# A change to a kernel

A Trainium2 kernel in Tile for eight cores. Each change is traced through the code before it is run; then its result is given, and at the end why.

## The inputs

From the reference program:

~~~python
kernel_name = 'mk_seq_postln_d2_jaxref_r4_5e042b'
~~~

The reference program's inputs, by name, type and shape, before any split over the cores:

~~~text
L0_attn_x: bfloat16 [8, 512, 256]
L0_attn_Wq: bfloat16 [256, 256]
L0_attn_bq: bfloat16 [256]
L0_attn_Wk: bfloat16 [256, 256]
L0_attn_bk: bfloat16 [256]
L0_attn_Wv: bfloat16 [256, 256]
L0_attn_bv: bfloat16 [256]
L0_attn_Wo: bfloat16 [256, 256]
L0_attn_bo: bfloat16 [256]
L0_attn_gamma: bfloat16 [256]
L0_attn_beta: bfloat16 [256]
L0_ffn_weight: bfloat16 [256, 256]
L1_attn_Wq: bfloat16 [256, 256]
L1_attn_Wkv: bfloat16 [128, 256]
L1_attn_Wproj: bfloat16 [256, 256]
L1_ffn_q_w: bfloat16 [1024, 256]
L1_ffn_k_w: bfloat16 [1024, 256]
L1_ffn_v_w: bfloat16 [64, 256, 128]
L1_ffn_o_w: bfloat16 [64, 128, 256]
L1_ffn_sel_v_w: bfloat16 [64, 256]
L1_ffn_sel_o_w: bfloat16 [64, 256]
L1_ffn_route_scale: bfloat16 [1]
~~~

## The kernel

This version passes the check below. Parts that the changes do not touch are left out, as marked.

~~~python
import heapq
import math
from contextlib import ExitStack as _Stack
import ml_dtypes
import numpy as np
from concourse import mybir
BF = mybir.dt.bfloat16
F32 = mybir.dt.float32
ALU = mybir.AluOpType
ACT = mybir.ActivationFunctionType
AX = mybir.AxisListType
NT = 4
CORES = ("core_a", "core_b", "hbm")
def input_shard_spec():
    return {"L0_attn_x": (CORES, None, None)}
def _const_tables():
    ident = np.eye(128, dtype=np.float32)
    p = np.arange(128)
    masks = (p[:, None] // 16 == np.arange(8)[None, :]).astype(np.float32)
    theta = 1.0 / 10000.0 ** (np.arange(0, 16, 2, dtype=np.float32) / 16)
    fr = np.arange(512, dtype=np.float32)[:, None] * theta[None, :]
    cos = np.concatenate([np.cos(fr), np.cos(fr)], axis=1)
    sin = np.concatenate([-np.sin(fr), np.sin(fr)], axis=1)
    cs = np.concatenate([cos, sin], axis=1).reshape(NT, 128, 32).transpose(1, 0, 2).reshape(128, NT * 32)
    return np.concatenate([ident, masks, cs], axis=1).astype(ml_dtypes.bfloat16)
class _Plan:
    def __init__(self):
        self.free = {}
        self.begin(0.0)
    def begin(self, t):
        self.cur, self.end, self.last, self.top = t, {}, None, t
    def op(self, eng, dur):
        t = self.cur + (0.15 if self.last not in (None, eng) else 0.0)
        t = max(t, self.free.get(eng, 0.0)) + dur
        self.free[eng] = self.end[eng] = self.cur = t
        self.last = eng
        self.top = max(self.top, t)
class _Eng:
    def __init__(self, plan, eng, name):
        self._p, self._e, self._n = plan, eng, name
        self._rows = 128
    def _cost(self, m, a, k):
        aps = [v for v in list(a) + list(k.values()) if hasattr(v, "shape") and hasattr(v, "dtype")]
        out = k.get("out", a[0] if a else None)
        n = math.prod(out.shape[1:])
        if self._n == "T":
            rows = k["lhsT"].shape[0] if "lhsT" in k else 128
            extra = 0.108 if rows != self._rows else 0.0
            self._rows = rows
            return extra + max((0.45 if self._p.cur < 65 else 0.56) * n / 1000, 0.03)
        if self._n == "S":
            return (0.26 if hasattr(k.get("bias"), "shape") and hasattr(k.get("scale"), "shape") else 0.06) + 0.833 * n / 1000
        if self._n == "G":
            return 0.15 + 0.85 * n / 1000
        if m == "reciprocal":
            return 0.05 + 0.0066 * n
        if m in ("bn_stats", "tensor_reduce"):
            n = max(math.prod(v.shape[1:]) for v in aps)
        return 0.065 + (1.04 if any(v.dtype == F32 and math.prod(v.shape[1:]) > 8 for v in aps) else 0.52) * n / 1000
    def __getattr__(self, m):
        f = getattr(self._e, m)
        def call(*a, **k):
            self._p.op(self._n, self._cost(m, a, k))
            return f(*a, **k)
        return call
def kernel(tc, ins, outs):
    nc = tc.nc
    out = outs[0]
    ins = {k: v[tuple(slice(None) for _ in v.shape)] for k, v in ins.items()}
    consts_np = _const_tables()
    consts_d = nc.inline_tensor(consts_np, name="ktab")
    bad = _emit(tc, ins, out, consts_d, consts_np.shape[1], False)
    with tc.If(bad != 0):
        _emit(tc, ins, out, consts_d, consts_np.shape[1], True)
def _emit(tc, ins, out, consts_d, n_consts, safe):
    nc = tc.nc
    plan = _Plan()
    V, S, G, T = (_Eng(plan, e, n) for e, n in ((nc.vector, "V"), (nc.scalar, "S"), (nc.gpsimd, "G"), (nc.tensor, "T")))
    Y, SQ, GQ = nc.sync, nc.scalar, nc.gpsimd
    with (
        tc.sbuf_pool(name="persist", bufs=1) as pp,
        tc.sbuf_pool(name="work", bufs=2) as wp,
        tc.tile_pool(name="dscr", bufs=1, space=_dram()) as dp,
# ... lines 84 to 86 left out
        tc.tile_pool(name="psc", bufs=3, space=_psum()) as psc,
        tc.tile_pool(name="pmm", bufs=3, space=_psum()) as pmm,
        tc.tile_pool(name="poa", bufs=2, space=_psum()) as poa,
    ):
        e2 = stk2.enter_context(tc.tile_pool(name="mid", bufs=1))
        ep = stk.enter_context(tc.tile_pool(name="early", bufs=1))
        tok = {"mm": [0.0] * 3, "sc": [0.0] * 3, "p0": [0.0] * 5, "p0s": [0.0] * 4, "qz": [0.0] * (1 if safe else 2), "p1": [0.0] * 6, "acc": [0.0] * 2, "xg": [0.0] * 2, "wc0": [0.0] * 2, "wc1": [0.0] * 4}
        def take(r):
            t = min(tok[r]) if tok[r] else plan.cur
            if tok[r]:
                tok[r].remove(t)
            else:
                owed[r] = owed.get(r, 0) + 1
            plan.cur = max(plan.cur, t)
        owed = {}
        def give(r, n=1):
            for _ in range(n):
                if owed.get(r):
                    owed[r] -= 1
                else:
                    tok[r].append(plan.cur)
        def avail(r, n=1):
            while len(tok[r]) < n or sorted(tok[r])[n - 1] > plan.cur + 0.3:
                yield max(0.25, sorted(tok[r])[n - 1] - plan.cur) if len(tok[r]) >= n else 0.25
        def mm():
            take("mm")
            return pmm.tile([128, 512], F32, tag="mm", name="mm")
        def mmb():
            take("mm")
            return pmm.tile([128, 1024], BF, tag="mm", name="mmb")
        x_sb = ep.tile([128, NT, 256], BF, name="x_sb")
        Y.dma_start(out=x_sb[:], in_=ins["L0_attn_x"][0].rearrange("(n p) d -> p n d", p=128))
        consts = pp.tile([128, n_consts], BF, name="consts")
        SQ.dma_start(out=consts[:], in_=consts_d[:, :])
# ... lines 121 to 123 left out
        def wload(name, eng, pool=None, tag=None):
            w = ins[name]
            kw = dict(tag=tag, bufs=2) if tag else {}
            t = (pool or ep).tile([128, w.shape[0] // 128, w.shape[1]], BF, name=name + "_sb", **kw)
            eng.dma_start(out=t[:], in_=w.rearrange("(k p) n -> p k n", p=128))
            return t
        wq0 = wload("L0_attn_Wq", Y)
        wk0 = wload("L0_attn_Wk", SQ)
        wv0 = wload("L0_attn_Wv", Y)
        with nc.allow_non_contiguous_dma(reason="small bias columns"):
            bq = ep.tile([128, 2, 1], BF, name="bq")
            Y.dma_start(out=bq[:], in_=ins["L0_attn_bq"].rearrange("(k p o) -> p k o", p=128, o=1))
            bk = ep.tile([128, 2, 1], BF, name="bk")
            Y.dma_start(out=bk[:], in_=ins["L0_attn_bk"].rearrange("(k p o) -> p k o", p=128, o=1))
        rows = ep.tile([128, 4, 256], BF, name="rows")
        G.memset(rows[:, 1, :], 0.0)
        GQ.dma_start(out=rows[0:1, 1, :], in_=ins["L0_attn_bo"].unsqueeze(0))
        bo_row = rows[:, 1, :]
        for j, nm in ((0, "L0_attn_bv"), (2, "L0_attn_gamma"), (3, "L0_attn_beta")):
            GQ.dma_start(out=rows[:, j, :], in_=ins[nm].unsqueeze(0).to_broadcast([128, 256]))
        bv_b, _, gam_b, bet_b = (rows[:, j, :] for j in range(4))
        rs_b = pp.tile([128, 1], BF, name="rs_b")
        GQ.dma_start(out=rs_b[:], in_=ins["L1_ffn_route_scale"].unsqueeze(0).to_broadcast([128, 1]))
        wo0 = wload("L0_attn_Wo", Y)
        wt_n = wload("L0_ffn_weight", SQ)
        wq1_n = wload("L1_attn_Wq", Y)
        wkv1_n = wload("L1_attn_Wkv", SQ)
        wp1_n = wload("L1_attn_Wproj", Y)
        sel_n = ep.tile([128, 256], BF, name="sel_n")
        Y.dma_start(out=sel_n[0:64, :], in_=ins["L1_ffn_sel_v_w"][:, :])
        Y.dma_start(out=sel_n[64:128, :], in_=ins["L1_ffn_sel_o_w"][:, :])
        qw_n = wload("L1_ffn_q_w", Y, wp, "xg")
        kw_n = wload("L1_ffn_k_w", Y, wp, "xg")
        vw = pp.tile([128, 64, 2, 128], BF, name="vw")
        vsrc = ins["L1_ffn_v_w"].rearrange("e (k p) n -> p e k n", p=128)
        for h in range(8):
            Y.dma_start(out=vw[:, 8 * h:8 * h + 8], in_=vsrc[:, 8 * h:8 * h + 8])
        SQ.preload_act_table_set("natural_log_exp_and_others")
        eps_t = pp.tile([128, 1], F32, name="eps_t")
        G.memset(eps_t[:], 1e-5)
        one_t = pp.tile([128, 1], F32, name="one_t")
        G.memset(one_t[:], 1.0)
        ones = pp.tile([128, 128], F32, name="ones")
        G.memset(ones[:], 1.0)
        ones_b = pp.tile([128, 128], BF, name="ones_b")
        G.memset(ones_b[:], 1.0)
        def tpose(dst_slices, src_slices, evac):
            n = len(src_slices)
            ps = mmb()
            for j, s in enumerate(src_slices):
                T.transpose(ps[:, 128 * j:128 * j + 128], s, ident)
            yield 0.0
            evac(dst_slices, ps[:, 0:128 * n])
            give("mm")
        def vcopy(o, i):
            V.tensor_copy(o, i)
        def scopy(o, i):
            S.copy(o, i)
        rden_all = pp.tile([128, NT, 40], F32, name="rden_all")
        hm = wp.tile([128, 8, 128], BF, tag="gb", bufs=2, name="hm")
        G.tensor_copy(hm[:], hmask.unsqueeze(2).to_broadcast([128, 8, 128]))
        xT = ep.tile([128, 2, 512], BF, name="xT")
# ... lines 186 to 188 left out
        xb = ep.tile([128, NT, 256], F32, name="xb")
        q0T = ep.tile([128, 2, 512], BF, name="q0T")
        k0T = ep.tile([128, 2, 512], BF, name="k0T")
        v0 = ep.tile([128, NT, 16, 17], BF, name="v0")
# ... lines 193 to 204 left out
        flags = set()
        def need(f):
            while f not in flags:
                yield 0.5
        def g_v0():
            for n in range(NT):
                yield from avail("mm")
                ps = mm()
                for k in range(2):
                    T.matmul(ps[:, 0:256], lhsT=xT[:, k, 128 * n:128 * n + 128], rhs=wv0[:, k, :], start=k == 0, stop=k == 1)
                yield 0.0
                V.tensor_tensor(out=v0[:, n, :, 0:16], in0=ps[:, 0:256].rearrange("p (h d) -> p h d", h=16),
                                in1=bv_b.rearrange("p (h d) -> p h d", h=16), op=ALU.add)
                give("mm")
                flags.add(("v0", n))
                yield 0.1
        def g_xb():
            for n in range(NT):
                G.tensor_tensor(out=xb[:, n], in0=x_sb[:, n], in1=bet_b, op=ALU.add)
                flags.add(("xb", n))
                yield 0.1
        ternT = e2.tile([128, 2, 256], BF, name="ternT")
        wqkv1T = e2.tile([128, 2, 384], BF, name="wqkv1T")
        wp1T = e2.tile([128, 2, 256], BF, name="wp1T")
        selT = e2.tile([128, 2, 128], BF, name="selT")
        qwT = e2.tile([128, 2, 1024], BF, name="qwT")
        kwT = e2.tile([128, 2, 1024], BF, name="kwT")
        tsc = pp.tile([128, 3], F32, name="tsc")
        def g_tern():
            wabs = ep.tile([128, 512], BF, tag="tneg", name="wabs")
            asum = ep.tile([128, 1], F32, name="asum")
# ... lines 236 to 246 left out
            tern = ep.tile([128, 2, 256], BF, name="tern")
            tneg = ep.tile([128, 2, 256], BF, tag="tneg", name="tneg")
# ... lines 249 to 252 left out
            for c in range(2):
                yield from avail("mm")
                yield from tpose(ternT[:, c, :], [tern[:, r, 128 * c:128 * c + 128] for r in range(2)], vcopy)
                yield 0.1
            flags.add("tern")
        def g_w1():
            for c in range(2):
                yield from avail("mm")
                yield from tpose(wqkv1T[:, c, :], [wq1_n[:, 0, 128 * c:128 * c + 128], wq1_n[:, 1, 128 * c:128 * c + 128],
                                        wkv1_n[:, 0, 128 * c:128 * c + 128]], vcopy)
                yield 0.1
            for c in range(2):
                yield from avail("mm")
                yield from tpose(wp1T[:, c, :], [wp1_n[:, r, 128 * c:128 * c + 128] for r in range(2)], vcopy)
                yield 0.1
            yield from avail("mm")
            yield from tpose(selT[:].rearrange("p c n -> p (c n)"), [sel_n[:, 0:128], sel_n[:, 128:256]], vcopy)
            flags.add("w1")
            yield 0.1
        def g_wqk():
            for dst, src in ((kwT, kw_n), (qwT, qw_n)):
                for c in range(2):
                    for r0 in (0, 4):
                        yield from avail("mm")
                        yield from tpose(dst[:, c, 128 * r0:128 * r0 + 512],
                              [src[:, r, 128 * c:128 * c + 128] for r in range(r0, r0 + 4)], vcopy)
                        yield 0.1
            flags.add("wqk")
        def ln_stats(src, sl):
            st = wp.tile([128, 6], F32, tag="st" + sl, bufs=2, name="st")
            V.bn_stats(st[:], src)
            mv = wp.tile([128, 2], F32, tag="mv" + sl, bufs=2, name="mv")
            V.bn_aggr(mv[:], st[:])
            rstd = wp.tile([128, 1], F32, tag="rstd" + sl, bufs=2, name="rstd")
            yield 0.0
            S.activation(rstd[:], mv[:, 1:2], ACT.Ln, bias=eps_t[:])
            S.activation(rstd[:], rstd[:], ACT.Exp, scale=-0.5)
            yield 0.0
            return mv, rstd
        def ln_apply(dst, src, mv, rstd):
            V.tensor_scalar(out=dst, in0=src, scalar1=mv[:, 0:1], scalar2=rstd[:], op0=ALU.subtract, op1=ALU.mult)
        def ln_apply_act(dst, src, mv, rstd, sl):
            nb = wp.tile([128, 1], F32, tag="nb" + sl, bufs=2, name="nb")
            V.tensor_scalar(out=nb[:], in0=mv[:, 0:1], scalar1=rstd[:], scalar2=-1.0, op0=ALU.mult, op1=ALU.mult)
            yield 0.0
            S.activation(dst, src, ACT.Identity, scale=rstd[:], bias=nb[:])
        def tr_tok(src, tag):
            t = wp.tile([128, 2, 128], BF, tag=tag, bufs=1, name=tag)
            yield from avail("mm")
            yield from tpose(t[:].rearrange("p c n -> p (c n)"), [src[:, 0:128], src[:, 128:256]], vcopy)
            return t
        k1T = e2.tile([128, NT, 128], BF, name="k1T")
        v1 = e2.tile([128, NT, 4, 17], BF, name="v1")
        G.memset(v1[:, :, :, 16:17], 1.0)
        qpad = [e2.tile([128, 4, 4, 32], BF, name=f"qpad{i}") for i in range(2)]
        kpad = [e2.tile([128, 4, 32], BF, name=f"kpad{i}") for i in range(2)]
# ... lines 309 to 311 left out
        x3 = pp.tile([128, NT, 256], F32, name="x3")
        x3T = pp.tile([128, 2, 512], BF, name="x3T")
        qfT = pp.tile([128, 8, 512], BF, name="qfT")
        kfT = pp.tile([128, 8, 512], BF, name="kfT")
        vf = pp.tile([128, NT, 8, 129], BF, name="vf")
        G.memset(vf[:, :, :, 128:129], 1.0)
        gT = pp.tile([128, 512], BF, name="gT")
        god = dp.tile([NT, 128, 128], BF, name="god")
        OFF = [0.0, 0.1, 0.2, 0.3]
        def one_hot(h):
            return ident[:, h:h + 1].to_broadcast([128, 128])
        def negmax(nm, col, blocks, lhsT, masks):
            yield from avail("mm")
            ps = mm()
            w = 0
            for blk in blocks:
                T.matmul(ps[:, w:w + blk.shape[-1]], lhsT=lhsT, rhs=blk, start=True, stop=True)
                w += blk.shape[-1]
            yield 0.0
            sS = wp.tile([128, 512], F32, tag="sS", bufs=1, name="sS")
            V.tensor_copy(sS[:, 0:w], ps[:, 0:w])
            give("mm")
            for n, (pat, base, cm) in masks:
                G.affine_select(out=sS[:, n:n + 128], in_=sS[:, n:n + 128], pattern=[[pat, 128]], compare_op=ALU.is_ge,
                                fill=-3e38, base=base, channel_multiplier=cm)
            mx = wp.tile([128, 1], F32, tag="mx", bufs=2, name="mx")
            V.tensor_reduce(out=mx[:], in_=sS[:, 0:w], axis=AX.X, op=ALU.max)
            V.tensor_scalar(out=nm[:, col:col + 1], in0=mx[:], scalar1=-1.0, scalar2=None, op0=ALU.mult)
            yield 0.0
        def nm_tile(tag):
            nm = wp.tile([128, 128], BF, tag="nm" + tag, bufs=1, name="nm")
            G.memset(nm[:], 0.0)
            return nm
        def nm_transpose(nm, dst):
            yield from avail("mm")
            yield from tpose(dst, [nm[:]], vcopy)
        def g_exp0(i, j, p0, sc, cnt):
            S.activation(p0[:, j].rearrange("p h t -> p (h t)"), sc[:], ACT.Exp, scale=0.25)
            give("sc")
            if j == i:
                yield 0.0
                G.affine_select(out=p0[:, j], in_=p0[:, j], pattern=[[0, 4], [1, 128]], compare_op=ALU.is_ge,
                                fill=0.0, base=0, channel_multiplier=-1)
                yield 0.0
                cnt[0] += 1
        def g_exp1(i, j, jj, p1, sc, cnt):
            S.activation(p1[:, jj].rearrange("p r t -> p (r t)"), sc[:], ACT.Exp, scale=0.25)
            give("sc")
            yield 0.0
            if j == i:
                pat, base, cm = [[0, 4], [1, 128]], 0, -1
            else:
                pat, base, cm = [[0, 4], [-1, 128]], -1, 1
            G.affine_select(out=p1[:, jj], in_=p1[:, jj], pattern=pat, compare_op=ALU.is_ge, fill=0.0, base=base,
                            channel_multiplier=cm)
            yield 0.0
            cnt[0] += 1
        slots = [0, 1, 2, 3]
        VOFF = 0.4
        def g_main(i):
            nk = i + 1
            p0s, cnt, off = {}, [0], OFF[i]
            if i:
                yield from need(("p0", i - 1))
            yield from avail("qz")
            take("qz")
            qz = ep.tile([128, 16, 128], BF, tag="qz", bufs=1 if safe else 2, name="qz")
            for c in range(2):
                V.tensor_tensor(out=qz[:, 8 * c:8 * c + 8, :], in0=q0T[:, c, 128 * i:128 * i + 128].unsqueeze(1).to_broadcast([128, 8, 128]),
                                in1=hm[:], op=ALU.mult)
                yield 0.0
            if safe:
                nm = nm_tile("0")
                for h in range(16):
                    yield from negmax(nm, h, [k0T[:, h // 8, 0:128 * nk]], qz[:, h, :], [(128 * i, (-1, 0, 1))])
                nmT = wp.tile([128, 128], BF, tag="nmT0", bufs=1, name="nmT")
                yield from nm_transpose(nm, nmT[:])
            pt = "p0" if i > 1 else "p0s"
            for hg in range(4):
                yield from avail(pt)
                take(pt)
                p0 = ep.tile([128, 4 if i > 1 else 2, 4, 128], BF, tag=pt, bufs=5 if i > 1 else 4, name="p0")
                p0s[hg] = p0
                for j in range(nk):
                    yield from avail("sc")
                    take("sc")
                    sc = psc.tile([128, 512], F32, tag="sc", name="sc")
                    T.matmul(sc[:], lhsT=k0T[:, hg // 2, 128 * j:128 * j + 128], rhs=qz[:, 4 * hg:4 * hg + 4, :], start=True, stop=not safe)
                    if safe:
                        for r in range(4):
                            T.matmul(sc[:, 128 * r:128 * r + 128], lhsT=one_hot(4 * hg + r), rhs=nmT[:], start=False, stop=r == 3)
                    push(plan.cur, off, g_exp0(i, j, p0, sc, cnt))
                    yield 0.0
            give("qz")
            flags.add(("p0", i))
            yield 0.1
            yield from need(("v0", i))
# ... lines 409 to 423 left out
            o = wp.tile([128, 16, 16], BF, tag="oo" + sl, bufs=1, name="o0")
# ... lines 425 to 437 left out
            y = wp.tile([128, 256], F32, tag="bf" + sl, bufs=1, name="y0")
# ... lines 439 to 442 left out
            pre = wp.tile([128, 256], F32, tag="pre" + sl, bufs=1, name="pre")
# ... lines 444 to 447 left out
            x1 = wp.tile([128, 256], BF, tag="xx" + sl, bufs=1, name="x1")
            ln_apply(x1[:], pre[:], mv, rstd)
            x1r = wp.tile([128, 256], F32, tag="xr" + sl, bufs=1, name="x1r")
# ... lines 451 to 461 left out
            pre = wp.tile([128, 256], F32, tag="pre" + sl, bufs=1, name="pre")
# ... lines 463 to 466 left out
            x2 = wp.tile([128, 256], BF, tag="xx" + sl, bufs=1, name="x2")
            ln_apply(x2[:], pre[:], mv, rstd)
            x2r = wp.tile([128, 256], F32, tag="xr" + sl, bufs=1, name="x2r")
# ... lines 470 to 481 left out
            sq = wp.tile([128, 20, 16], F32, tag="bf" + sl, bufs=1, name="sq")
            S.activation(sq[:], qk, ACT.Square)
            S.copy(v1[:, i, :, 0:16], ps[:, 320:384].rearrange("p (h d) -> p h d", d=16))
            ss = wp.tile([128, 20], F32, tag="ss" + sl, bufs=1, name="ss")
# ... lines 486 to 495 left out
            qn = wp.tile([128, 20, 16], BF, tag="ba" + sl, bufs=1, name="qn")
            V.tensor_tensor(out=qn[:], in0=qk, in1=ss[:].unsqueeze(2).to_broadcast([128, 20, 16]), op=ALU.mult)
            give("mm")
            ra = wp.tile([128, 20, 16], BF, tag="bb" + sl, bufs=1, name="ra")
            rb = wp.tile([128, 20, 16], BF, tag="bc" + sl, bufs=1, name="rb")
# ... lines 501 to 510 left out
            qT = wp.tile([128, 4, 128], BF, tag="bq" + sl, bufs=1, name="q1T")
# ... lines 512 to 528 left out
            if safe:
# ... lines 530 to 534 left out
                nmT1 = wp.tile([128, 128], BF, tag="nmT1", bufs=1, name="nmT1")
                yield from nm_transpose(nm, nmT1[:])
            for g in range(4):
                yield from avail("p1")
                take("p1")
                p1 = e2.tile([128, 2, 4, 128], BF, tag="p1", bufs=6, name="p1")
                p1s.append(p1)
                yield from avail("sc", nj)
                for jj, j in enumerate(js):
                    take("sc")
                    sc = psc.tile([128, 512], F32, tag="sc", name="sc")
# ... lines 546 to 568 left out
            o = wp.tile([128, 16, 16], BF, tag="oo" + sl, bufs=1, name="o1")
# ... lines 570 to 580 left out
            pre = wp.tile([128, 256], F32, tag="pre" + sl, bufs=1, name="pre")
# ... lines 582 to 585 left out
            x3b = wp.tile([128, 256], BF, tag="xx" + sl, bufs=1, name="x3b")
# ... lines 587 to 593 left out
            x3l = wp.tile([128, 256], BF, tag="oo" + sl, bufs=1, name="x3l")
# ... lines 595 to 606 left out
            lg = wp.tile([128, 16, 8], F32, tag="ba" + sl, bufs=1, name="lg")
            V.tensor_copy(lg[:].rearrange("p g e -> p (g e)"), ps[:, 0:128])
            pe = wp.tile([128, 16, 8], F32, tag="bb" + sl, bufs=1, name="pe")
# ... lines 610 to 614 left out
            m1 = wp.tile([128, 16], F32, tag="m1" + sl, bufs=1, name="m1")
            yield 0.0
            V.tensor_reduce(out=m1[:], in_=lg[:], axis=AX.X, op=ALU.max)
            eq = wp.tile([128, 16, 8], F32, tag="bf" + sl, bufs=1, name="eq")
            V.tensor_tensor(out=eq[:], in0=lg[:], in1=m1[:].unsqueeze(2).to_broadcast([128, 16, 8]), op=ALU.is_ge)
            l2 = wp.tile([128, 16, 8], F32, tag="bc" + sl, bufs=1, name="l2")
            V.scalar_tensor_tensor(out=l2[:], in0=eq[:], scalar=-3e38, in1=lg[:], op0=ALU.mult, op1=ALU.add)
            m2 = wp.tile([128, 16], F32, tag="m2" + sl, bufs=1, name="m2")
# ... lines 623 to 626 left out
            sm = wp.tile([128, 16], F32, tag="sm" + sl, bufs=1, name="sm")
# ... lines 628 to 631 left out
            gt = wp.tile([128, 16, 8], BF, tag="bq" + sl, bufs=1, name="gt")
# ... lines 633 to 637 left out
            yield 0.0
            V.tensor_copy(gT[:, ts], pst[:, 0:128])
            give("mm")
            slots.append(slot)
            Y.dma_start(out=god[i], in_=gT[:, ts])
            yield 0.1
            vq.append((plan.cur + 5.0, i))
            if not vbusy:
                vbusy.append(1)
                push(plan.cur + 5.0, VOFF, g_v())
            yield from need("wqk")
            for wT, dst in ((kwT, kfT), (qwT, qfT)):
                for h0 in (0, 4):
                    yield from avail("mm")
                    ps = mm()
                    for h in range(4):
                        for k in range(2):
                            T.matmul(ps[:, 128 * h:128 * h + 128], lhsT=wT[:, k, 128 * (h0 + h):128 * (h0 + h) + 128],
                                     rhs=x3T[:, k, ts], start=k == 0, stop=k == 1)
                    yield 0.0
                    S.copy(dst[:, h0:h0 + 4, ts], ps[:].rearrange("p (h t) -> p h t", h=4))
                    give("mm")
                    yield "T"
            mains.append(i)
            if len(mains) == NT:
                push(plan.cur, 0.0, g_att("a"))
                push(plan.cur + 0.5, 0.0, g_att("b"))
        mains, mstk = [], _Stack()
        vq, vbusy, vdone, parked = [], [], [], []
        def g_vmm(i, h, ps, xg):
            h4 = h % 4
            for e in range(8):
                for k in range(2):
                    T.matmul(ps[:, 128 * h4:128 * h4 + 128], lhsT=xg[:, k, e, :], rhs=vw[:, 8 * h + e, k, :],
                             start=e == 0 and k == 0, stop=e == 7 and k == 1)
            give("xg")
            if h4 < 3:
                return
            yield 0.0
            hh = h // 4
            S.copy(vf[:, i, hh * 4:hh * 4 + 4, 0:128], ps[:].rearrange("p (h d) -> p h d", h=4))
            give("acc")
            vdone.append(i)
            if len(vdone) == 2 * NT:
                mstk.close()
                for off, g in parked:
                    push(plan.cur, off, g)
            yield 0.0
        def g_v():
            while vq:
                t, i = vq.pop(0)
                if t > plan.cur:
                    yield t - plan.cur
                ts = slice(128 * i, 128 * i + 128)
                for hh in range(2):
                    yield from avail("acc")
                    take("acc")
                    ps = poa.tile([128, 512], F32, tag="acc", name="vacc")
                    for h4 in range(4):
                        h = hh * 4 + h4
                        if h % 2 == 0:
                            gb = wp.tile([128, 2, 8, 128], BF, tag="gb", bufs=2, name="gb")
                            Y.dma_start(out=gb[:].rearrange("p h e t -> p (h e t)"),
                                        in_=god[i, 8 * h:8 * h + 16, :].rearrange("e t -> (e t)").unsqueeze(0).to_broadcast([128, 2048]))
                        yield from avail("xg")
                        take("xg")
                        xg = wp.tile([128, 2, 8, 128], BF, tag="xg", bufs=2, name="xg")
                        for k in range(2):
                            V.tensor_tensor(out=xg[:, k], in0=x3T[:, k, ts].unsqueeze(1).to_broadcast([128, 8, 128]),
                                            in1=gb[:, h % 2], op=ALU.mult)
                            if k == 0:
                                yield 0.0
                        push(plan.cur + 0.1, 0.4, g_vmm(i, h, ps, xg))
                        yield 0.0
            vbusy.clear()
        heap = []
        seq = iter(range(10**9))
        early = [9]
        def push(t, off, g):
            heapq.heappush(heap, (t + off, next(seq), t, off, g))
        def run():
            while heap:
                _, _, t, off, g = heapq.heappop(heap)
                plan.begin(t)
                assert t < 5000.0, "emission order is stuck"
                try:
                    r = next(g)
                except StopIteration:
                    continue
                if r == "park":
                    if len(vdone) < 2 * NT:
                        parked.append((off, g))
                    else:
                        push(plan.cur, off, g)
                elif isinstance(r, str):
                    push(plan.end.get(r, plan.cur), off, g)
                else:
                    push(plan.top + max(r, 0.2), off, g)
        late = {}
        def left_early():
            early[0] -= 1
            if early[0]:
                return
            stk.close()
            late["lp"] = lp = ltk.enter_context(tc.tile_pool(name="late", bufs=1, reuse_waits="tile"))
            late["mine"] = lp.tile([128, NT, 256], BF, name="mine")
            late["ow"] = ow = lp.tile([128, 64, 256], BF, name="ow")
            osrc = ins["L1_ffn_o_w"].rearrange("e p d -> p e d")
            def g_ow():
                for h in range(8):
                    Y.dma_start(out=ow[:, 8 * h:8 * h + 8], in_=osrc[:, 8 * h:8 * h + 8])
                    yield 4.0
            push(plan.cur, 0.0, g_ow())
        def early_chain(g):
            yield from g
            left_early()
        heads = [(qh, h) for qh in range(2) for h in range(8)]
        oacc, wctx = {}, {}
        oq, obusy = [], []
        def g_att(w):
            lp = late["lp"]
            while heads:
                qh, h = heads.pop(0)
                qs = slice(256 * qh, 256 * qh + 256)
                gb = lp.tile([128, 2, 8, 128], BF, tag="gbo" + w, name="gbo")
                Y.dma_start(out=gb[:].rearrange("p n e t -> p n (e t)"),
                            in_=god[2 * qh:2 * qh + 2, 64 + 8 * h:72 + 8 * h, :].rearrange("n e t -> n (e t)").unsqueeze(0).to_broadcast([128, 2, 1024]))
                pf = lp.tile([128, NT, 256], BF, tag="pf" + w, name="pf")
                if safe:
                    nmTf = wp.tile([128, 256], BF, tag="nmTf" + w, bufs=1, name="nmTf")
                    for q in range(2):
                        nm = nm_tile("f" + w)
                        yield from negmax(nm, h, [kfT[:, h, :]], qfT[:, h, 256 * qh + 128 * q:256 * qh + 128 * q + 128], [])
                        yield from nm_transpose(nm, nmTf[:, 128 * q:128 * q + 128])
                for j2 in range(2):
                    yield from avail("sc")
                    take("sc")
                    sc = psc.tile([128, 2, 256], F32, tag="sc", name="sc")
                    for j in range(2):
                        T.matmul(sc[:, j, :], lhsT=kfT[:, h, 128 * (2 * j2 + j):128 * (2 * j2 + j) + 128],
                                 rhs=qfT[:, h, qs], start=True, stop=not safe)
                        if safe:
                            T.matmul(sc[:, j, :], lhsT=one_hot(h), rhs=nmTf[:], start=False, stop=True)
                    yield 0.0
                    S.activation(pf[:, 2 * j2:2 * j2 + 2, :], sc[:], ACT.Exp, scale=1.0 / math.sqrt(128.0))
                    give("sc")
                    yield "T" if j2 == 0 else 0.1
                yield "park"
                yield from avail("mm")
                av = mm()
                for q in range(2):
                    for j in range(NT):
                        T.matmul(av[:, 129 * q:129 * q + 129], lhsT=pf[:, j, 128 * q:128 * q + 128], rhs=vf[:, j, h, :],
                                 start=j == 0, stop=j == NT - 1)
                yield 0.1
                avv = av[:, 0:258].rearrange("p (q d) -> p q d", q=2)
                rd = rden_all[:, 2 * qh:2 * qh + 2, 32 + h:33 + h]
                V.reciprocal(rd, avv[:, :, 128:129])
                ctx = wp.tile([128, 2, 128], BF, tag="ctx" + w, bufs=1, name="ctx")
                V.tensor_tensor(out=ctx[:], in0=avv[:, :, 0:128], in1=rd.to_broadcast([128, 2, 128]), op=ALU.mult)
                give("mm")
                ndone.append(h)
                if len(ndone) == 16 and not safe:
                    push(plan.cur + 0.2, 1.0, g_flag())
                yield 0.1
                yield from avail("mm")
# ... lines 804 to 807 left out
                ctxT = wp.tile([128, 256], BF, tag="ctxT" + w, bufs=1, name="ctxT")
                S.copy(ctxT[:], pst[:, 0:256])
                give("mm")
                yield 0.1
                for q in range(2):
                    yield from avail(f"wc{q}")
                    take(f"wc{q}")
                    wc = lp.tile([128, 8, 128], BF, tag=f"wc{q}", bufs=(2, 4)[q], name="wc")
                    cq = slice(128 * q, 128 * q + 128)
                    V.tensor_tensor(out=wc[:], in0=ctxT[:, cq].unsqueeze(1).to_broadcast([128, 8, 128]), in1=gb[:, q], op=ALU.mult)
                    wctx[2 * qh + q, h] = wc
                    lag = 0 if q == 0 or qh == 0 else 2
                    if h >= lag:
                        oq.append((2 * qh + q, h - lag))
                    if h == 7:
                        oq.extend((2 * qh + q, hh) for hh in range(8 - lag, 8))
                    if not obusy:
                        obusy.append(1)
                        push(plan.cur + 0.1, 0.3, g_o())
                yield 0.1
        def g_o():
            ow = late["ow"]
            while oq:
                i, h = oq.pop(0)
                if i not in oacc:
                    yield from avail("acc")
                    take("acc")
                    oacc[i] = poa.tile([128, 512], F32, tag="acc", name="oacc")
                ps = oacc[i][:, 0:256]
                for e in range(8):
                    T.matmul(ps, lhsT=wctx[i, h][:, e, :], rhs=ow[:, 8 * h + e, :],
                             start=h == 0 and e == 0, stop=h == 7 and e == 7)
                give(f"wc{i % 2}")
                if h == 7:
                    push(plan.cur + 0.1, -1.0, g_out(i))
                yield 0.0
            obusy.clear()
        ndone, flag = [], []
        def g_flag():
            rall = rden_all[:].rearrange("p n k -> p (n k)")
            ok = wp.tile([128, NT * 40], F32, tag="okf", bufs=1, name="okf")
            V.tensor_scalar(out=ok[:], in0=rall, scalar1=1e-30, scalar2=None, op0=ALU.is_ge)
            V.scalar_tensor_tensor(out=ok[:], in0=rall, scalar=1e30, in1=ok[:], op0=ALU.is_le, op1=ALU.mult)
            okp = wp.tile([128, 1], F32, tag="okp", bufs=1, name="okp")
            V.tensor_reduce(out=okp[:], in_=ok[:], axis=AX.X, op=ALU.min)
            yield 0.0
            oka = wp.tile([128, 8, 1], F32, tag="oka", bufs=1, name="oka")
# ... lines 855 to 863 left out
            tot = wp.tile([128, 1], F32, tag="tot", bufs=1, name="tot")
            V.tensor_reduce(out=tot[:], in_=ps[:, 0:8], axis=AX.X, op=ALU.min)
            give("mm")
            badt = pp.tile([128, 1], mybir.dt.int32, name="badt")
            V.tensor_scalar(out=badt[:], in0=tot[:], scalar1=127.5, scalar2=None, op0=ALU.is_lt)
            flag.append(badt)
        def g_out(i):
            pre = wp.tile([128, 256], F32, tag="pre0", bufs=1, name="pre")
            V.tensor_tensor(out=pre[:], in0=oacc[i][:, 0:256], in1=x3[:, i, :], op=ALU.add)
            give("acc")
            mv, rstd = yield from ln_stats(pre[:], "0")
            mine = late["mine"]
            ln_apply(mine[:, i, :], pre[:], mv, rstd)
            yield 0.1
            ev = wp.tile([128, 8, 256], BF, tag="gb", bufs=2, name="ev")
            with tc.collective(replica_groups=[list(range(8))], shared_outs=[ev[:]], sems=1) as cc:
                (recv,) = cc.sems
                cc.remote_dma_broadcast_einops(ev[:], mine[:, i, :], remote_sem=recv, repeat="R p f -> S p R f")
                cc.wait_inc(recv, 16, acquire=[ev[:]])
            Y.dma_start(out=out[:, 128 * i:128 * i + 128, :].rearrange("r p d -> p r d"), in_=ev[:])
        def g_warm():
            scratch = poa.tile([128, 512], F32, tag="acc", name="scratch")
            while plan.cur < 60.0 and not vbusy:
                for _ in range(2):
                    T.matmul(scratch[:, 0:256], lhsT=ident, rhs=consts[:, 0:256], start=True, stop=True)
                yield 1.4
        plan.free.clear()
        for t, off, g in ((5.0, 0.0, early_chain(g_v0())), (7.0, 0.0, g_main(0)), (8.5, 0.3, early_chain(g_xb())), (8.0, 0.1, g_main(1)), (9.0, 0.1, early_chain(g_tern())),
                          (9.0, 0.2, g_main(2)), (12.0, 0.2, early_chain(g_w1())), (10.0, 0.3, g_main(3)), (20.0, 0.2, early_chain(g_wqk()))):
# ... lines 893 to 895 left out
        E = mybir.EngineType
# ... lines 897 to 901 left out
def _psum():
    from concourse import bass
    return bass.MemoryType.PSUM
def _dram():
    from concourse import bass
    return bass.MemoryType.DRAM
~~~

## The check

Each version is built for the chip and then run in the instruction-level simulator with its race detector on. The run must end, and the outputs must be finite and agree with the reference within bounds. A version can fail by a data race, a semaphore race, a deadlock, NaN or inf, wrong values, a read of memory that it has not written, or a refusal by the build. The simulator fills memory that was never written with NaN and refuses most reads of bytes that still belong to an earlier tile. Tile gives a tile its slot at its first write; tiles of one tag take their slots in the order in which the code first writes them, while other ready work may be reordered; a deadlock over slots is found when the kernel is built.

## Change 1, to the kernel above

~~~diff
--- before.py
+++ after.py
@@ -51,7 +51,7 @@
         if self._n == "S":
             return (0.26 if hasattr(k.get("bias"), "shape") and hasattr(k.get("scale"), "shape") else 0.06) + 0.833 * n / 1000
         if self._n == "G":
-            return 0.15 + 0.85 * n / 1000
+            return 0.15 + (1.9 if m == "tensor_tensor" else 0.85) * n / 1000
         if m == "reciprocal":
             return 0.05 + 0.0066 * n
         if m in ("bn_stats", "tensor_reduce"):
@@ -90,7 +90,7 @@
     ):
         e2 = stk2.enter_context(tc.tile_pool(name="mid", bufs=1))
         ep = stk.enter_context(tc.tile_pool(name="early", bufs=1))
-        tok = {"mm": [0.0] * 3, "sc": [0.0] * 3, "p0": [0.0] * 5, "p0s": [0.0] * 4, "qz": [0.0] * (1 if safe else 2), "p1": [0.0] * 6, "acc": [0.0] * 2, "xg": [0.0] * 2, "wc0": [0.0] * 2, "wc1": [0.0] * 4}
+        tok = {"mm": [0.0] * 3, "sc": [0.0] * 3, "p0": [0.0] * 5, "p0s": [0.0] * 4, "qz": [0.0] * (1 if safe else 2), "p1": [0.0] * 6, "acc": [0.0] * 2, "xg": [0.0] * 4, "wc0": [0.0] * 2, "wc1": [0.0] * 4}
         def take(r):
             t = min(tok[r]) if tok[r] else plan.cur
             if tok[r]:
@@ -152,8 +152,14 @@
         sel_n = ep.tile([128, 256], BF, name="sel_n")
         Y.dma_start(out=sel_n[0:64, :], in_=ins["L1_ffn_sel_v_w"][:, :])
         Y.dma_start(out=sel_n[64:128, :], in_=ins["L1_ffn_sel_o_w"][:, :])
-        qw_n = wload("L1_ffn_q_w", Y, wp, "xg")
-        kw_n = wload("L1_ffn_k_w", Y, wp, "xg")
+        def wload2(name):
+            w = ins[name].rearrange("(k p) n -> p k n", p=128)
+            ts = [wp.tile([128, 4, 256], BF, tag="xg", bufs=4, name=name + "_sb") for _ in range(2)]
+            for r in range(2):
+                Y.dma_start(out=ts[r][:], in_=w[:, 4 * r:4 * r + 4, :])
+            return ts
+        qw_n = wload2("L1_ffn_q_w")
+        kw_n = wload2("L1_ffn_k_w")
         vw = pp.tile([128, 64, 2, 128], BF, name="vw")
         vsrc = ins["L1_ffn_v_w"].rearrange("e (k p) n -> p e k n", p=128)
         for h in range(8):
@@ -275,7 +281,7 @@
                     for r0 in (0, 4):
                         yield from avail("mm")
                         yield from tpose(dst[:, c, 128 * r0:128 * r0 + 512],
-                              [src[:, r, 128 * c:128 * c + 128] for r in range(r0, r0 + 4)], vcopy)
+                              [src[r0 // 4][:, r, 128 * c:128 * c + 128] for r in range(4)], vcopy)
                         yield 0.1
             flags.add("wqk")
         def ln_stats(src, sl):
@@ -380,6 +386,7 @@
                 V.tensor_tensor(out=qz[:, 8 * c:8 * c + 8, :], in0=q0T[:, c, 128 * i:128 * i + 128].unsqueeze(1).to_broadcast([128, 8, 128]),
                                 in1=hm[:], op=ALU.mult)
                 yield 0.0
+            flags.add(("qz", i))
             if safe:
                 nm = nm_tile("0")
                 for h in range(16):
@@ -660,30 +667,38 @@
                     yield "T"
             mains.append(i)
             if len(mains) == NT:
+                hq.extend(heads)
+                push(plan.cur, 0.5, g_score())
                 push(plan.cur, 0.0, g_att("a"))
                 push(plan.cur + 0.5, 0.0, g_att("b"))
         mains, mstk = [], _Stack()
-        vq, vbusy, vdone, parked = [], [], [], []
-        def g_vmm(i, h, ps, xg):
-            h4 = h % 4
-            for e in range(8):
-                for k in range(2):
-                    T.matmul(ps[:, 128 * h4:128 * h4 + 128], lhsT=xg[:, k, e, :], rhs=vw[:, 8 * h + e, k, :],
+        vq, vbusy, vdone = [], [], []
+        def g_vmm(i, h, ps, xh, cnt):
+            for k in range(2):
+                for e in range(8):
+                    T.matmul(ps[:, 128 * (h % 4):128 * (h % 4) + 128], lhsT=xh[k][:, e, :], rhs=vw[:, 8 * h + e, k, :],
                              start=e == 0 and k == 0, stop=e == 7 and k == 1)
-            give("xg")
-            if h4 < 3:
+                give("xg")
+            cnt[0] += 1
+            if cnt[0] < 4:
                 return
             yield 0.0
             hh = h // 4
             S.copy(vf[:, i, hh * 4:hh * 4 + 4, 0:128], ps[:].rearrange("p (h d) -> p h d", h=4))
             give("acc")
-            vdone.append(i)
+            vdone.append((i, hh))
             if len(vdone) == 2 * NT:
                 mstk.close()
-                for off, g in parked:
-                    push(plan.cur, off, g)
-            yield 0.0
+            yield 0.0
+        def g_xg(i, h, ps, xh, gb, eng, cnt):
+            for k in range(2):
+                eng.tensor_tensor(out=xh[k][:], in0=x3T[:, k, 128 * i:128 * i + 128].unsqueeze(1).to_broadcast([128, 8, 128]),
+                                  in1=gb[:, h % 2], op=ALU.mult)
+                if k == 0:
+                    yield 0.0
+            push(plan.cur + 0.1, VOFF, g_vmm(i, h, ps, xh, cnt))
         def g_v():
+            yield from need(("qz", NT - 1))
             while vq:
                 t, i = vq.pop(0)
                 if t > plan.cur:
@@ -693,21 +708,25 @@
                     yield from avail("acc")
                     take("acc")
                     ps = poa.tile([128, 512], F32, tag="acc", name="vacc")
-                    for h4 in range(4):
+                    cnt, gbs = [0], {}
+                    for h4 in (3, 0, 1, 2):
                         h = hh * 4 + h4
-                        if h % 2 == 0:
-                            gb = wp.tile([128, 2, 8, 128], BF, tag="gb", bufs=2, name="gb")
+                        if h // 2 not in gbs:
+                            gbs[h // 2] = gb = wp.tile([128, 2, 8, 128], BF, tag="gb", bufs=2, name="gb")
+                            h0 = h - h % 2
                             Y.dma_start(out=gb[:].rearrange("p h e t -> p (h e t)"),
-                                        in_=god[i, 8 * h:8 * h + 16, :].rearrange("e t -> (e t)").unsqueeze(0).to_broadcast([128, 2048]))
-                        yield from avail("xg")
-                        take("xg")
-                        xg = wp.tile([128, 2, 8, 128], BF, tag="xg", bufs=2, name="xg")
+                                        in_=god[i, 8 * h0:8 * h0 + 16, :].rearrange("e t -> (e t)").unsqueeze(0).to_broadcast([128, 2048]))
+                        eng = G if h4 == 3 else V
+                        yield from avail("xg", 2)
+                        xh = []
                         for k in range(2):
-                            V.tensor_tensor(out=xg[:, k], in0=x3T[:, k, ts].unsqueeze(1).to_broadcast([128, 8, 128]),
-                                            in1=gb[:, h % 2], op=ALU.mult)
-                            if k == 0:
-                                yield 0.0
-                        push(plan.cur + 0.1, 0.4, g_vmm(i, h, ps, xg))
+                            take("xg")
+                            xh.append(wp.tile([128, 8, 128], BF, tag="xg", bufs=4, name="xg"))
+                        args = (i, h, ps, xh, gbs[h // 2], eng, cnt)
+                        if h4 == 3:
+                            push(plan.cur, 0.0, g_xg(*args))
+                        else:
+                            yield from g_xg(*args)
                         yield 0.0
             vbusy.clear()
         heap = []
@@ -724,12 +743,7 @@
                     r = next(g)
                 except StopIteration:
                     continue
-                if r == "park":
-                    if len(vdone) < 2 * NT:
-                        parked.append((off, g))
-                    else:
-                        push(plan.cur, off, g)
-                elif isinstance(r, str):
+                if isinstance(r, str):
                     push(plan.end.get(r, plan.cur), off, g)
                 else:
                     push(plan.top + max(r, 0.2), off, g)
@@ -753,20 +767,17 @@
             left_early()
         heads = [(qh, h) for qh in range(2) for h in range(8)]
         oacc, wctx = {}, {}
-        oq, obusy = [], []
-        def g_att(w):
-            lp = late["lp"]
-            while heads:
-                qh, h = heads.pop(0)
+        oq, obusy, pend, fin, on = [], [], {}, {}, {}
+        def g_score():
+            for qh, h in heads:
                 qs = slice(256 * qh, 256 * qh + 256)
-                gb = lp.tile([128, 2, 8, 128], BF, tag="gbo" + w, name="gbo")
-                Y.dma_start(out=gb[:].rearrange("p n e t -> p n (e t)"),
-                            in_=god[2 * qh:2 * qh + 2, 64 + 8 * h:72 + 8 * h, :].rearrange("n e t -> n (e t)").unsqueeze(0).to_broadcast([128, 2, 1024]))
-                pf = lp.tile([128, NT, 256], BF, tag="pf" + w, name="pf")
+                yield from avail("p1")
+                take("p1")
+                pf = e2.tile([128, NT, 256], BF, tag="p1", bufs=6, name="pf")
                 if safe:
-                    nmTf = wp.tile([128, 256], BF, tag="nmTf" + w, bufs=1, name="nmTf")
+                    nmTf = wp.tile([128, 256], BF, tag="nmTf", bufs=1, name="nmTf")
                     for q in range(2):
-                        nm = nm_tile("f" + w)
+                        nm = nm_tile("f")
                         yield from negmax(nm, h, [kfT[:, h, :]], qfT[:, h, 256 * qh + 128 * q:256 * qh + 128 * q + 128], [])
                         yield from nm_transpose(nm, nmTf[:, 128 * q:128 * q + 128])
                 for j2 in range(2):
@@ -778,17 +789,33 @@
                                  rhs=qfT[:, h, qs], start=True, stop=not safe)
                         if safe:
                             T.matmul(sc[:, j, :], lhsT=one_hot(h), rhs=nmTf[:], start=False, stop=True)
+                    push(plan.cur, 0.5, g_expf(pf, j2, sc, (qh, h)))
                     yield 0.0
-                    S.activation(pf[:, 2 * j2:2 * j2 + 2, :], sc[:], ACT.Exp, scale=1.0 / math.sqrt(128.0))
-                    give("sc")
-                    yield "T" if j2 == 0 else 0.1
-                yield "park"
+        def g_expf(pf, j2, sc, key):
+            S.activation(pf[:, 2 * j2:2 * j2 + 2, :], sc[:], ACT.Exp, scale=1.0 / math.sqrt(128.0))
+            give("sc")
+            yield 0.0
+            if j2 == 1:
+                pfs[key] = pf
+        pfs, hq = {}, []
+        def g_att(w):
+            lp = late["lp"]
+            while hq:
+                qh, h = hq.pop(0)
+                gb = lp.tile([128, 2, 8, 128], BF, tag="gbo" + w, name="gbo")
+                Y.dma_start(out=gb[:].rearrange("p n e t -> p n (e t)"),
+                            in_=god[2 * qh:2 * qh + 2, 64 + 8 * h:72 + 8 * h, :].rearrange("n e t -> n (e t)").unsqueeze(0).to_broadcast([128, 2, 1024]))
+                yield 0.0
+                while (qh, h) not in pfs or sum(x == h // 4 for _, x in vdone) < NT:
+                    yield 0.3
+                pf = pfs[qh, h]
                 yield from avail("mm")
                 av = mm()
                 for q in range(2):
                     for j in range(NT):
                         T.matmul(av[:, 129 * q:129 * q + 129], lhsT=pf[:, j, 128 * q:128 * q + 128], rhs=vf[:, j, h, :],
                                  start=j == 0, stop=j == NT - 1)
+                give("p1")
                 yield 0.1
                 avv = av[:, 0:258].rearrange("p (q d) -> p q d", q=2)
                 rd = rden_all[:, 2 * qh:2 * qh + 2, 32 + h:33 + h]
@@ -816,11 +843,12 @@
                     cq = slice(128 * q, 128 * q + 128)
                     V.tensor_tensor(out=wc[:], in0=ctxT[:, cq].unsqueeze(1).to_broadcast([128, 8, 128]), in1=gb[:, q], op=ALU.mult)
                     wctx[2 * qh + q, h] = wc
-                    lag = 0 if q == 0 or qh == 0 else 2
-                    if h >= lag:
-                        oq.append((2 * qh + q, h - lag))
-                    if h == 7:
-                        oq.extend((2 * qh + q, hh) for hh in range(8 - lag, 8))
+                    i = 2 * qh + q
+                    pend.setdefault(i, []).append(h)
+                    fin[i] = fin.get(i, 0) + 1
+                    lag = 2 if i == 3 and fin[i] < 8 else 0
+                    while len(pend[i]) > lag:
+                        oq.append((i, pend[i].pop(0)))
                     if not obusy:
                         obusy.append(1)
                         push(plan.cur + 0.1, 0.3, g_o())
@@ -836,9 +864,10 @@
                 ps = oacc[i][:, 0:256]
                 for e in range(8):
                     T.matmul(ps, lhsT=wctx[i, h][:, e, :], rhs=ow[:, 8 * h + e, :],
-                             start=h == 0 and e == 0, stop=h == 7 and e == 7)
+                             start=i not in on and e == 0, stop=on.get(i) == 7 and e == 7)
+                on[i] = on.get(i, 0) + 1
                 give(f"wc{i % 2}")
-                if h == 7:
+                if on[i] == 8:
                     push(plan.cur + 0.1, -1.0, g_out(i))
                 yield 0.0
             obusy.clear()
~~~

### Trace

1. Hunks in order.
- `_cost`: G `tensor_tensor` planned at 1.9 ns per element; planning only.
- `tok["xg"]`: 2 becomes 4.
- `wload2`: q_w and k_w each as two `[128, 4, 256]` tiles, tag "xg", bufs 4.
- `g_wqk`: indexes `src[r0 // 4][:, r]`.
- `g_main`: sets `("qz", i)` and, at the end, fills `hq` and pushes `g_score`.
- `g_vmm`/`g_xg`/`g_v`: xg halves per k, head 3 of four on G, order (3, 0, 1, 2), `cnt`, two live `gb`.
- `run`: "park" removed.
- `g_score`/`g_expf`/`g_att`: scores split off, `pf` moved to tag "p1" of `e2`.
- `pend`, `fin`, `on`: output accumulation in any head order.

2. Space. The old xg tile was 8·256·2 = 4096 B, two of them 8192 B. The new halves are 4·256·2 = 2048 B and 8·128·2 = 2048 B, four of them 8192 B. `pf` is 4·256·2 = 2048 B, and the p1 tile `[128, 2, 4, 128]` is also 2048 B with the same `bufs=6`. Two `pf` tags leave `late`, and one `nmTf` and one `nm` tag leave the safe pass. Nothing grows.

3. Weights. q_w has 1024 rows, so k = 8; `w[:, 4 * r:4 * r + 4, :]` covers chunks 0-3 and 4-7. For r0 = 4 the reads are `src[1][:, 0..3]`, which are chunks 4-7. The four DMAs write all bytes before the transposes read them.

4. Is `hm` a trap? It lives under tag "gb" with bufs 2, and `g_v` now opens two gb tiles in its first half: `h // 2 == 1`, then 0. The second must have the slot of `hm`, whose last reader is the qz multiply of block 3. `yield from need(("qz", NT - 1))` places that reader earlier in the code. Block 3 reaches it through `("p0", 2)` and a qz token, which nothing in `g_v` supplies. There is no cycle.

5. gb contents. For h = 3, `h0` = 2, rows 16..31 are fetched, and `gb[:, 1]` is rows 24..31, which is 8·3 onward. For h = 0, `h0` = 0 and `gb[:, 0]` is rows 0..7. Heads 1 and 2 find their tile in `gbs`. For hh = 1, h = 7 fetches rows 48..63 and uses 56..63. All are right.

6. xg slots, first trips. Head 3 takes two tokens and its writes go to G; head 0 takes the other two and writes on V. Head 1 must find two tokens, which come from the `give("xg")` calls of head 0, after its matmuls are emitted. Could a gb slot and an xg slot wait on each other? Suppose G's second half of head 3 is emitted late. Head 7 can take the pair of head 2, but head 4 then finds no pair until head 3 (or the later head 7) has been through `g_vmm`, which is pushed only after both halves are written. So V cannot put head 4's first write, with its dependence on the gb slot held by head 3, ahead of head 3's own second half. The cycle cannot form.

7. Operands on G: `x3T`, `gb` and `xh` are all in SBUF, bf16, 128 partitions, `[128, 8, 128]`. The Trainium skill's GPSIMD page bars PSUM, and none is touched.

8. PSUM in `g_vmm`. Four column ranges share one bank of `vacc`. As the skill's PSUM page states, `first_mm` clears the bits of the whole bank, so two open groups would lose sums. Each `g_vmm` emits its 16 matmuls without a yield, with start at k = 0, e = 0 and stop at k = 1, e = 7, so the groups are emitted one after another in whatever head order, and same-bank TensorE work keeps queue order. Finished data stays. `cnt[0]` reaches 4 only after all four heads, and then `S.copy` evacuates.

9. What replaces "park"? `g_att` loops until the key is in `pfs` and `sum(x == h // 4 for _, x in vdone)` is 4. For h = 0..3 that is the hh = 0 evacuation of all four blocks; for 4..7 it is hh = 1. Each `vf[:, j, h, :]` read thus has its writer earlier in the code. `pfs[key]` is set by `g_expf` after its j2 = 1 exponent; the j2 = 0 one was pushed at an earlier time, so both halves are written.

10. p1 tokens. Six exist; `g_score` takes one per head and `g_att` gives it after the av matmuls, so heads 0..5 go ahead and head 6 waits for head 0. V work needs no p1 token, so heads 4 and 5 waiting for hh = 1 stop nothing. The mains' own p1 gives lie in lines left out, as does what `mstk` holds; nothing printed closes `e2` before the end.

11. acc tokens. `g_att` may now start while `vacc` of (3, hh = 1) is open. Tokens: `vacc` one, `oacc[0]` one; `g_o` waits for `oacc[1]` until the copy gives its token. `g_v` and `g_vmm` never wait on `g_o`. It clears.

12. Accumulation in any order. `start=i not in on and e == 0` fires on the first head; `on.get(i) == 7` stops on the eighth; `on[i] == 8` pushes `g_out` once. For i = 3, `pend` holds two until `fin` is 8, leaving two of four wc1 tokens, and the eighth drains it. All 8 heads reach `oq`.

13. Could `(2, 0)` enter `oq` before `(0, 7)`? Then `g_o` would wait for an acc token that only `g_out(0)` or `g_out(1)` returns, and the emission would stick. Chain a pops (0,6) and then (1,0), b pops (0,7). Block 0's wc0 for head 7 needs the token of head 5, which `oq` frees about two turns (some 2.3 us) before that of head 6. Chain a must first do av, reciprocal, ctx, transpose and copy, roughly 3 us planned, to ask again. An overtake by a whole head is not shown, though the margin is not large, and part of `g_att` is left out.

14. Safe pass: `g_score` serially reuses `nmTf` and `nm`; column h with `one_hot(h)` still match, and Tile orders the overwrite after the reading matmuls.

15. Weighing: no fault is established. The riskiest new access is the second gb tile over the bytes of `hm`, closed by `need(("qz", NT - 1))`; the remaining doubt is the order of the two chains in step 13, which would end in a stuck emission. The forecast is a pass.

Verdict before the run: it passes the check (chance of passing: 75 in 100).

### Result

The version passed the check.

## Why change 1 passed

A near version deadlocked:

~~~text
concourse.bass_interp.DeadlockException: Deadlock detected!
Tile gb_4975 (needed by I-4976, InstDMACopy from kernel.py::717) is waiting for a slot of tag 'gb' (without tag= or offset=, a tile's tag is its name) of pool 'work' (bufs=2); all of that tag's slots are held by gb_4970, hm_3457.
If the tiles on a line above must be live at the same time, raise bufs= for their tag or give some of them another tag.
Core 0, ins I-4979, InstTensorTensor from kernel.py::64 deadlocked waiting for instruction I-4976, InstDMACopy from kernel.py::717 to complete in instruction I-4979
[cut]
~~~

From that version to this one:

~~~diff
--- before.py
+++ after.py
@@ -387,4 +387,5 @@
                                 in1=hm[:], op=ALU.mult)
                 yield 0.0
+            flags.add(("qz", i))
             if safe:
                 nm = nm_tile("0")
@@ -679,6 +680,4 @@
                              start=e == 0 and k == 0, stop=e == 7 and k == 1)
                 give("xg")
-                if k == 0:
-                    yield 0.0
             cnt[0] += 1
             if cnt[0] < 4:
@@ -700,4 +699,5 @@
             push(plan.cur + 0.1, VOFF, g_vmm(i, h, ps, xh, cnt))
         def g_v():
+            yield from need(("qz", NT - 1))
             while vq:
                 t, i = vq.pop(0)
@@ -768,5 +768,5 @@
         heads = [(qh, h) for qh in range(2) for h in range(8)]
         oacc, wctx = {}, {}
-        oq, obusy = [], []
+        oq, obusy, pend, fin, on = [], [], {}, {}, {}
         def g_score():
             for qh, h in heads:
@@ -844,9 +844,10 @@
                     V.tensor_tensor(out=wc[:], in0=ctxT[:, cq].unsqueeze(1).to_broadcast([128, 8, 128]), in1=gb[:, q], op=ALU.mult)
                     wctx[2 * qh + q, h] = wc
-                    lag = 0 if q == 0 or qh == 0 else 2
-                    if h >= lag:
-                        oq.append((2 * qh + q, h - lag))
-                    if h == 7:
-                        oq.extend((2 * qh + q, hh) for hh in range(8 - lag, 8))
+                    i = 2 * qh + q
+                    pend.setdefault(i, []).append(h)
+                    fin[i] = fin.get(i, 0) + 1
+                    lag = 2 if i == 3 and fin[i] < 8 else 0
+                    while len(pend[i]) > lag:
+                        oq.append((i, pend[i].pop(0)))
                     if not obusy:
                         obusy.append(1)
@@ -864,7 +865,8 @@
                 for e in range(8):
                     T.matmul(ps, lhsT=wctx[i, h][:, e, :], rhs=ow[:, 8 * h + e, :],
-                             start=h == 0 and e == 0, stop=h == 7 and e == 7)
+                             start=i not in on and e == 0, stop=on.get(i) == 7 and e == 7)
+                on[i] = on.get(i, 0) + 1
                 give(f"wc{i % 2}")
-                if h == 7:
+                if on[i] == 8:
                     push(plan.cur + 0.1, -1.0, g_out(i))
                 yield 0.0
~~~

The version holds where `g_v` opens its second `gb` tile. Heads run in the order `(3, 0, 1, 2)`, so the first `gb` serves heads 2 and 3 and stays live until head 2, the last trip. Head 0 opens another. Tag 'gb' has two slots, and `hm` shares it, so head 0's tile needs the slot of `hm`, whose readers are the `in1=hm[:]` multiplies in `g_main`.

`yield from need(("qz", NT - 1))`, fed by `flags.add(("qz", i))`, makes the code emit block 3's multiplies first.

The near version lacks both lines. Its message says the slots are "held by gb_4970, hm_3457", and that InstTensorTensor I-4979 waits for the DMA I-4976 into gb_4975. Likely I-4979 is head 0's multiply on VectorE, with a later `hm` reader and head 2's read of gb_4970 behind it on that in-order queue. Neither slot could be freed. The message gives the holders and the waiter; the code gives the readers behind it; the written order on VectorE is fixed by the kernel's `tc.manual_schedule`, which lies in a left-out line.

The original kernel was protected by its order: each `gb` served two consecutive heads and was finished before the next was opened, so one slot could rotate while `hm` kept the other. A deadlock over slots is found when the kernel is built, so the near version gave no outputs to judge.

On a chip. No chip run of this version is shown, and a pass in the simulator leaves that open.

The trace in hindsight. The forecast was right, by the right cause. Step 4 decided it: second `gb`, the slot of `hm`, the `need` line.

Step 11 is false in "g_v and g_vmm never wait on g_o": `g_v` runs `yield from avail("acc")` on the two tokens that `g_o` also takes, and a token that `g_o` has taken comes back only from `g_out`. It holds only once `g_v` has taken its last one.

Step 6's "cannot form" is not proved, since its own "(or the later head 7)" leaves a route open.

Not asked: whether xg writes could precede the `g_wqk` transposes that free the weight slots. The pass settles that, step 6 and step 13's overtake for this version.

Steps 10 and 13 rested partly on left-out lines, step 13 also on planned times.

To carry over. When a reordering makes two tiles of a tag with two slots live at once, list every earlier tile under that tag and check that its last reader is emitted before the new tile's first consumer on the same engine, where `tc.manual_schedule` fixes that engine's order.
